# Rescheduling the hand-over from the last attention steps to the first expert chunk, across ScalarE, VectorE and TensorE

A Trainium2 kernel in raw Bass, reviewed for correctness before it was run.

## The reference

~~~python
import numpy as np
import jax
import jax.numpy as jnp
def _softmax(x, axis=-1):
    return jax.nn.softmax(x, axis=axis)
def _gelu(x):
    return jax.nn.gelu(x, approximate=True)
def _silu(x):
    return jax.nn.silu(x)
def _sigmoid(x):
    return jax.nn.sigmoid(x)
def _layernorm(x, axis=-1, eps=1e-05):
    m = jnp.mean(x, axis=axis, keepdims=True)
    v = jnp.var(x, axis=axis, keepdims=True)
    return (x - m) / jnp.sqrt(v + eps)
def _scatter_add(tgt, idx, src, axis=0):
    return tgt.at[idx].add(src)
def _segment_sum(src, seg, n):
    return jax.ops.segment_sum(src, seg, n)
kernel_name = 'mk_xattn_ffn_d1_seqx_r8_72af74'
def setup_inputs(seed: int=0):
    np.random.seed(seed)
    _w = jnp.asarray
    def _rec_inputs():
        import jax
        import jax.numpy as jnp
        _rk = jax.random.key(seed)
        x = -9.806e-05 + 1 * jax.random.normal(jax.random.fold_in(_rk, 1), (4, 512, 128), jnp.float32)
        _lenS = 512 - jax.random.randint(jax.random.fold_in(_rk, 7), (4,), 0, max(1, 512 // 4) + 1, jnp.int32)
        _lenS2 = 77 - jax.random.randint(jax.random.fold_in(_rk, 8), (4,), 0, max(1, 77 // 4) + 1, jnp.int32)
        _ctx_1024P = jax.random.normal(jax.random.fold_in(_rk, 11), (4, 16, 128), jnp.float32)
        _ctx_1024c = jax.random.dirichlet(jax.random.fold_in(_rk, 511), 0.3 * jnp.ones((16,), jnp.float32), (4, 77))
        _ctx_1024t = jnp.einsum('bsk,bkd->bsd', _ctx_1024c, _ctx_1024P)
        _ctx_1024t = _ctx_1024t * jax.lax.rsqrt(jnp.mean(jnp.square(_ctx_1024t)) + 1e-12) * 0.953939
        ctx_1024 = -1.52775e-05 + 0.999936 * (_ctx_1024t + 0.3 * jax.random.normal(jax.random.fold_in(_rk, 611), (4, 77, 128), jnp.float32))
        return (x, ctx_1024)
    x, ctx_1024 = _rec_inputs()
    def _L0_xattn_setup():
        import jax, jax.numpy as jnp
        import numpy as np
        D = 128
        NUM_ITERS = 3
        EPS = 1e-06
        SCALE = D ** (-0.5)
        def rmsnorm(x, w, eps=EPS):
            return x * jax.lax.rsqrt(jnp.mean(x * x, axis=-1, keepdims=True) + eps) * w
        def gru_cell(x, h, wih, whh, bih, bhh):
            gx = x @ wih.T + bih
            gh = h @ whh.T + bhh
            xr, xz, xn = jnp.split(gx, 3, axis=-1)
            hr, hz, hn = jnp.split(gh, 3, axis=-1)
            r = jax.nn.sigmoid(xr + hr)
            z = jax.nn.sigmoid(xz + hz)
            n = jnp.tanh(xn + r * hn)
            return (1.0 - z) * n + z * h
        key = jax.random.key(seed)
        ks = jax.random.split(key, 8)
        B, K, M, d = (8, 64, 512, D)
        w_std = d ** (-0.5)
        return {'slots': jax.random.normal(ks[0], (B, K, d), jnp.float32), 'P': jax.random.normal(ks[1], (B, M, d), jnp.float32), 'Wq': jax.random.normal(ks[2], (d, d), jnp.float32) * w_std, 'Wk': jax.random.normal(ks[3], (d, d), jnp.float32) * w_std, 'Wv': jax.random.normal(ks[4], (d, d), jnp.float32) * w_std, 'gru_wih': jax.random.normal(ks[5], (3 * d, d), jnp.float32) * w_std, 'gru_whh': jax.random.normal(ks[6], (3 * d, d), jnp.float32) * w_std, 'gru_bih': jnp.zeros((3 * d,), jnp.float32), 'gru_bhh': jnp.zeros((3 * d,), jnp.float32), 'slot_norm_w': jnp.ones((d,), jnp.float32), 'input_norm_w': jnp.ones((d,), jnp.float32)}
    _L0_xattn_all = _L0_xattn_setup()
    _L0_xattn_in = {k: v for k, v in _L0_xattn_all.items() if k in ('Wq', 'Wk', 'Wv', 'gru_wih', 'gru_whh', 'gru_bih', 'gru_bhh', 'slot_norm_w', 'input_norm_w')}
    del _L0_xattn_all
    def _L0_ffn_setup():
        import jax, jax.numpy as jnp
        import numpy as np
        TOP_K = 2
        def _gelu(x):
            return jax.nn.gelu(x, approximate=False)
        key = jax.random.key(seed)
        ks = jax.random.split(key, 6)
        B, S, D, F, E = (2, 256, 128, 256, 8)
        sc_g = 1.0 / np.sqrt(D)
        def xav(k, shape, fan_in, fan_out):
            lim = np.sqrt(6.0 / (fan_in + fan_out))
            return jax.random.uniform(k, shape, jnp.float32, -lim, lim)
        return {'x': jax.random.normal(ks[0], (B, S, D), jnp.float32), 'Wg': xav(ks[1], (D, E), D, E), 'Wu': xav(ks[2], (E, D, F), D, F), 'Wd': xav(ks[3], (E, F, D), F, D), 'W1': xav(ks[4], (D, F), D, F), 'W2': xav(ks[5], (F, D), F, D)}
    _L0_ffn_all = _L0_ffn_setup()
    _L0_ffn_in = {k: v for k, v in _L0_ffn_all.items() if k in ('Wg', 'Wu', 'Wd', 'W1', 'W2')}
    del _L0_ffn_all
    return {'x': x, 'ctx_1024': ctx_1024, 'L0_xattn_Wq': _L0_xattn_in['Wq'], 'L0_xattn_Wk': _L0_xattn_in['Wk'], 'L0_xattn_Wv': _L0_xattn_in['Wv'], 'L0_xattn_gru_wih': _L0_xattn_in['gru_wih'], 'L0_xattn_gru_whh': _L0_xattn_in['gru_whh'], 'L0_xattn_gru_bih': _L0_xattn_in['gru_bih'], 'L0_xattn_gru_bhh': _L0_xattn_in['gru_bhh'], 'L0_xattn_slot_norm_w': _L0_xattn_in['slot_norm_w'], 'L0_xattn_input_norm_w': _L0_xattn_in['input_norm_w'], 'L0_ffn_Wg': _L0_ffn_in['Wg'], 'L0_ffn_Wu': _L0_ffn_in['Wu'], 'L0_ffn_Wd': _L0_ffn_in['Wd'], 'L0_ffn_W1': _L0_ffn_in['W1'], 'L0_ffn_W2': _L0_ffn_in['W2']}
def reference(x, ctx_1024, L0_xattn_Wq, L0_xattn_Wk, L0_xattn_Wv, L0_xattn_gru_wih, L0_xattn_gru_whh, L0_xattn_gru_bih, L0_xattn_gru_bhh, L0_xattn_slot_norm_w, L0_xattn_input_norm_w, L0_ffn_Wg, L0_ffn_Wu, L0_ffn_Wd, L0_ffn_W1, L0_ffn_W2):
    import jax
    import jax.numpy as jnp
    def _L0_xattn_ref(slots, P, Wq, Wk, Wv, gru_wih, gru_whh, gru_bih, gru_bhh, slot_norm_w, input_norm_w):
        import jax, jax.numpy as jnp
        import numpy as np
        D = 128
        NUM_ITERS = 3
        EPS = 1e-06
        SCALE = D ** (-0.5)
        def rmsnorm(x, w, eps=EPS):
            return x * jax.lax.rsqrt(jnp.mean(x * x, axis=-1, keepdims=True) + eps) * w
        def gru_cell(x, h, wih, whh, bih, bhh):
            gx = x @ wih.T + bih
            gh = h @ whh.T + bhh
            xr, xz, xn = jnp.split(gx, 3, axis=-1)
            hr, hz, hn = jnp.split(gh, 3, axis=-1)
            r = jax.nn.sigmoid(xr + hr)
            z = jax.nn.sigmoid(xz + hz)
            n = jnp.tanh(xn + r * hn)
            return (1.0 - z) * n + z * h
        Pn = rmsnorm(P, input_norm_w)
        k_proj = Pn @ Wk.T
        v_proj = Pn @ Wv.T
        for _ in range(NUM_ITERS):
            sn = rmsnorm(slots, slot_norm_w)
            q_proj = sn @ Wq.T
            scores = jnp.einsum('bkd,bmd->bkm', q_proj, k_proj) * SCALE
            attn = jax.nn.softmax(scores, axis=-2)
            attn = attn / (jnp.sum(attn, axis=-1, keepdims=True) + EPS)
            updates = jnp.einsum('bkm,bmd->bkd', attn, v_proj)
            slots = gru_cell(updates, slots, gru_wih, gru_whh, gru_bih, gru_bhh)
        return slots
    def _L0_ffn_ref(x, Wg, Wu, Wd, W1, W2):
        import jax, jax.numpy as jnp
        import numpy as np
        TOP_K = 2
        def _gelu(x):
            return jax.nn.gelu(x, approximate=False)
        B, S, D = x.shape
        E = Wu.shape[0]
        T = B * S
        xt = x.reshape(T, D)
        probs = jax.nn.softmax(xt @ Wg, axis=-1)
        topv, topi = jax.lax.top_k(probs, TOP_K)
        topv = topv / jnp.sum(topv, axis=-1, keepdims=True)
        cw = jnp.zeros((T, E), x.dtype).at[jnp.arange(T)[:, None], topi].set(topv)
        h = _gelu(jnp.einsum('td,edf->tef', xt, Wu))
        y = jnp.einsum('tef,efd->ted', h, Wd)
        moe = jnp.einsum('ted,te->td', y, cw)
        shared = _gelu(xt @ W1) @ W2
        return (shared + moe).reshape(B, S, D)
    x = x + _L0_xattn_ref(_layernorm(x, axis=-1), ctx_1024, L0_xattn_Wq, L0_xattn_Wk, L0_xattn_Wv, L0_xattn_gru_wih, L0_xattn_gru_whh, L0_xattn_gru_bih, L0_xattn_gru_bhh, L0_xattn_slot_norm_w, L0_xattn_input_norm_w)
    x = x + _L0_ffn_ref(_layernorm(x, axis=-1), L0_ffn_Wg, L0_ffn_Wu, L0_ffn_Wd, L0_ffn_W1, L0_ffn_W2)
    return x
_drawn_inputs = setup_inputs
def setup_inputs(seed=0):
    import zlib
    import numpy as np
    out = dict(_drawn_inputs(seed))
    spreads = {'L0_xattn_gru_bih': (0.0, 0.1),
     'L0_xattn_gru_bhh': (0.0, 0.1),
     'L0_xattn_slot_norm_w': (1.0, 0.2),
     'L0_xattn_input_norm_w': (1.0, 0.2)}
    factors = {}
    for name, (base, spread) in spreads.items():
        noise = np.random.default_rng([zlib.crc32(name.encode()), seed]).standard_normal(out[name].shape)
        drawn = base * np.exp(spread * noise) if base else spread * noise
        out[name] = jnp.asarray(drawn.astype(out[name].dtype))
    for name, factor in factors.items():
        out[name] = (out[name] * factor).astype(out[name].dtype)
    return out
~~~

## The kernel before

This version passed the check below.

Parts that the change does not touch are left out, as marked.

~~~python
import concourse.bass as bass
from concourse import mybir
from contextlib import ExitStack
def slot_attention_moe_kernel(nc: bass.Bass, x, ctx_in, Wq, Wk, Wv, Wih, Whh, bih, bhh,
                              slot_w, input_w, Wg, Wu, Wd, W1, W2, out):
    fp32 = mybir.dt.float32
    f32r = mybir.dt.float32r
    ALU = mybir.AluOpType
    ACT = mybir.ActivationFunctionType
    AX = mybir.AxisListType
    B, S, D = x.shape
    M = ctx_in.shape[1]
    E, _, F = Wu.shape
    P = 128
    NT = S // P
    ROUNDS = 3
    STEPS = ROUNDS * B
    LAST = STEPS - B
    SCALE = float(D) ** -0.5
    RMS_EPS, SUM_EPS, LN_EPS = 1e-6, 1e-6, 1e-5
    FH = F // P
    NF = (E + 1) * FH
    NX = E * FH
    GATES = 3 * D
    NQ = 2 * NT
    WCOLS = 2 * NF * P
    WPART = WCOLS // LAST
    ROUTE = 9
    LAG = 4
    UPR, GR, HLR = 3, 3, 6
    VLOW = [0, 1, 3, 6, 9, 13, 16]
    GLOW = [f for f in range(NF) if f not in VLOW]
    ctx = ExitStack()
    with ctx:
        def sb(name, shape, dt=fp32):
            return ctx.enter_context(nc.sbuf_tensor(name, shape, dt))
        def sem(name):
            return ctx.enter_context(nc.semaphore(name))
# ... lines 39 to 130 left out
        bank = [ctx.enter_context(nc.psum_tensor(f"bank{i}", [P, S], fp32)) for i in range(8)]
        SMALL, SCORE, RMSB, SUMB, RB, ZB, HNB, XNB = bank
        VALS = [bank[4], bank[5], bank[7], bank[4]]
        T, MID, Y = bank[1], bank[2], bank[7]
        UP = [bank[0], bank[3], bank[4]]
        CB = [bank[5], bank[6]]
# ... lines 137 to 194 left out
        def _(pool):
# ... lines 196 to 209 left out
            def low_half(s, b):
                pool.wait_ge(hi_ready, s + 1)
                nc.gpsimd.tensor_tensor(in_lo[:, b * S:(b + 1) * S], h_t[:, b, :],
                                        in_hi[:, b * S:(b + 1) * S].bitcast(fp32), ALU.subtract).then_inc(lo_ready, 1)
            def body(k, b, lo):
                on = lambda first, last: lo is None or first <= lo <= last
                if on(-2, STEPS - 3):
# ... lines 217 to 243 left out
            ln_pow(B, 0)
            def difference(s):
                pool.wait_ge(n_act, s + 1)
                pool.wait_ge(zd_ready, s)
                b = s % B
                nc.gpsimd.tensor_tensor(diff[:], h_t[:, b, :], nn[:, b % 2, :], ALU.subtract).then_inc(diff_ready, 1)
            difference(STEPS - 2)
            def chunk(c, static):
                for f in GLOW:
                    if f == 8 and static == 0:
# ... lines 254 to 264 left out
        def _(act):
# ... lines 266 to 276 left out
            def first_slots(b):
                act.wait_ge(ln_turned, b + 1)
                nc.scalar.activation(h_t[:, b, :], bank[6 + b % 2][:], ACT.Copy).then_inc(ln_copied, 1)
            def square(s, b, lo):
                if lo is None or lo >= B:
                    act.wait_ge(h_ready, s - B + 1)
                else:
                    act.wait_ge(ln_copied, s + 1)
                nc.scalar.activation(sq[:, b % 2, :], h_t[:, b, :], ACT.Square).then_inc(sq_ready, 1)
# ... lines 286 to 294 left out
            def body(k, b, lo, fill=lambda: None):
                on = lambda first, last: lo is None or first <= lo <= last
                if on(0, STEPS - 1):
                    act.wait_ge(attn_ready, k + 1)
# ... lines 299 to 302 left out
                    nc.scalar.activation(expo[:, p, :], score[:, p, :], ACT.Exp, bias=nmax[:, p:p + 1],
                                         scale=ctx_rms[:, (b + 1) % B:(b + 1) % B + 1],
                                         accum_out=esum[:, p:p + 1]).then_inc(exp_ready, 1)
                if on(-2, STEPS - 3):
                    high_half((b + 2) % B)
                fill()
                if on(1, STEPS - 1):
                    candidate(k - 1, (b - 1) % 2)
                if on(0, STEPS - 1):
                    if on(1, STEPS - 1):
                        act.wait_ge(rn_ready, k)
                    act.wait_ge(hn_done, k + 1)
                    nc.scalar.activation(hn[:], HNB[:], ACT.Identity, scale=0.5, bias=half_b[:, 2:3]).then_inc(hn_act, 1)
                    act.wait_ge(r_done, k + 1)
                    nc.scalar.activation(tr[:], RB[:], ACT.Tanh, scale=0.5, bias=half_b[:, 0:1]).then_inc(r_act, 1)
                    act.wait_ge(z_done, k + 1)
                    nc.scalar.activation(tz[:, b % 2, :], ZB[:], ACT.Tanh, scale=0.5, bias=half_b[:, 1:2]).then_inc(z_act, 1)
                if on(-2, STEPS - 3):
                    act.wait_ge(rms_spread, k + 3)
                    nc.scalar.activation(rms_b[:], RMSB[0:M, :], ACT.Copy).then_inc(rms_copied, 1)
                if on(0, STEPS - 4):
                    square(k + 3, (b + 3) % B, None if lo is None else lo + 3)
            def context_sums():
                act.wait_ge(in_ctx, 16)
                for b in range(B):
                    nc.scalar.activation(ctx_sq[:, b * D:(b + 1) * D], ctx_tok[:, b, :], ACT.Square,
                                         accum_out=ctx_ss[:, b:b + 1]).then_inc(ctx_squared, 1)
                first_slots(1)
                square(1, 1, 1)
            def first_values():
                act.wait_ge(pads_zeroed, 1)
# ... lines 334 to 342 left out
            square(0, 0, 0)
            body(-2, (-2) % B, -2, context_sums)
            act.wait_ge(gru_turned, 2)
            nc.scalar.activation(whh_hi[:], bank[5][:, 0:GATES], ACT.Copy).then_inc(whh_hi_ready, 1)
            act.wait_ge(valw_done, 1)
            nc.scalar.activation(val_w[:], bank[3][:, 0:GATES], ACT.Copy, scale=cols[:, 7:8]).then_inc(valw_ready, 1)
            act.wait_ge(ctx_rstd, 1)
            body(-1, (-1) % B, -1, first_values)
            vals_high(3)
            act.wait_ge(pads_zeroed, 2)
            act.wait_ge(bias_ready, 1)
            body(0, 0, 0, lambda: first_slots(3))
            with act.Fori(1, LAST - B + 2, B) as i:
                for j in range(B):
                    body(i + j, (1 + j) % B, None)
            def expert_input(b):
                act.wait_ge(ln_turned, B + b + 1)
                nc.scalar.activation(xn_t[:], MID[:], ACT.Copy).then_inc(ln_copied, 1)
                nc.scalar.activation(in_hi[:, bass.ds(b * S, S)], MID[:], ACT.Copy).then_inc(xn_hi_ready, 1)
            def first_input():
                nc.scalar.activation(warm[:], ones[:], ACT.Gelu)
                expert_input(0)
            for k in range(LAST + 1, STEPS - 1):
                body(k, k % B, k)
            body(STEPS - 1, (STEPS - 1) % B, STEPS - 1, first_input)
            def gap(b):
                act.wait_ge(gap_arg, b + 1)
                nc.scalar.activation(tgap[:], arg[:], ACT.Tanh).then_inc(gap_ready, 1)
            def hidden_high(c, f, wrapped):
                if f >= FH:
                    act.wait_ge(scaled, NX * c + f - FH + 1)
                if f >= HLR or wrapped:
                    act.wait_ge(down_done, NF * c + f - HLR + 1)
                if f == 0 and not wrapped:
                    act.wait_ge(xn_done, STEPS)
                src = gc if f >= FH else g
                nc.scalar.activation(g_hi[:, f % HLR, :], src[:, f % GR, :], ACT.Copy).then_inc(g_hi_ready, 1)
            def copy_y(c):
                act.wait_ge(down_done, NF * (c + 1))
                nc.scalar.activation(y_t, Y[:], ACT.Copy).then_inc(y_copied, 1)
            def chunk(c, static):
                for f in range(NF):
                    if f == 3 and static == 0:
                        gap(0)
                        candidate(STEPS - 1, (STEPS - 1) % 2)
                    if f == LAG and static != 0:
                        copy_y(c - 1)
                    if f == 9 and static != B - 1:
                        expert_input(c + 1)
                    if f == 15 and static != B - 1:
                        gap(c + 1)
                    if GR <= f < GR + FH:
                        act.wait_ge(v_lo_ready, len(VLOW) * c + f - GR + 1)
                    if f == 17 and static != B - 1:
                        act.wait_ge(cw_turned, c + 2)
                    act.wait_ge(up_done, NF * c + f + 1)
                    nc.scalar.activation(g[:, f % GR, :], UP[f % UPR][:], ACT.Gelu).then_inc(gelu_done, 1)
                    if f:
                        if f == 1 or f == 2:
                            act.wait_ge(gelu_done, NF * c + f)
                        hidden_high(c, f - 1, static != 0)
# ... lines 404 to 413 left out
        def _(dve):
# ... lines 415 to 422 left out
            nc.vector.tensor_copy(sel[:], sel_sum[:].unsqueeze(2).broadcast_to([2 * NQ, NQ, P])).then_inc(sel_ready, 1)
            def rows_at(b, j):
                return x_tok[:, bass.ds(b * NT + j, 1), :].rearrange("p o d -> p (o d)")
            def ln_spread(slot, b):
                for j in range(NT):
                    nc.vector.bn_stats(bn[:, slot, j, :], rows_at(b, j)).then_inc(ln_stats, 1)
            def ln_gather(slot):
                for j in range(NT):
                    nc.vector.bn_aggr(mv[:, slot, j, :], bn[:, slot, j, :]).then_inc(ln_mv, 1)
            def ln_args(n, slot):
                dve.wait_ge(ln_mv, NT * (n + 1))
                nc.vector.tensor_scalar(var_e[:, slot, :], mv[:, slot, :, 1], LN_EPS, None, ALU.add).then_inc(ln_var, 1)
            def ln_stat(n, slot, b):
                ln_spread(slot, b)
                dve.wait_ge(ln_stats, NT * (n + 1))
                ln_gather(slot)
                ln_args(n, slot)
            def normalise(n, slot, b, turned):
                dve.wait_ge(ln_rstd, n + 1)
                if turned is not None:
# ... lines 443 to 462 left out
            def vals_low(b):
# ... lines 464 to 466 left out
                nc.vector.scalar_tensor_tensor(vals_lo[0:M, b, :], VALS[b][0:M, 0:GATES], ctx_rms[:, b:b + 1],
                                               vals_hi[0:M, b, :].bitcast(fp32), ALU.mult, ALU.subtract).then_inc(vals_ready, 1)
            def reset(s):
                dve.wait_ge(r_act, s + 1)
                dve.wait_ge(hn_act, s + 1)
                nc.vector.scalar_tensor_tensor(rn[:], tr[:], 1.0, hn[:], ALU.add, ALU.mult).then_inc(rn_ready, 1)
            def argument(s):
                dve.wait_ge(xn_done, s + 1)
                dve.wait_ge(rn_ready, s + 1)
                nc.vector.tensor_tensor(pre[:], rn[:], XNB[:], ALU.add).then_inc(pre_ready, 1)
            def difference(s, b):
                dve.wait_ge(n_act, s + 1)
                nc.vector.tensor_tensor(diff[:], h_t[:, b, :], nn[:, b % 2, :], ALU.subtract).then_inc(diff_ready, 1)
            def scaled_difference(s, b):
                dve.wait_ge(diff_ready, s + 1)
                nc.vector.scalar_tensor_tensor(zd[:], tz[:, b % 2, :], 1.0, diff[:], ALU.add, ALU.mult).then_inc(zd_ready, 1)
            def new_slots(s, b):
                dve.wait_ge(zd_ready, s + 1)
                nc.vector.scalar_tensor_tensor(h_t[:, b, :], zd[:], 0.5, nn[:, b % 2, :],
                                               ALU.mult, ALU.add).then_inc(h_ready, 1)
# ... lines 487 to 492 left out
            def weights(s, p):
                nc.vector.scalar_tensor_tensor(attn[:], expo[:, p, :], rsum[:, p:p + 1], SUMB[0:M, :],
                                               ALU.mult, ALU.mult).then_inc(attn_ready, 1)
            def row_arguments():
                dve.wait_ge(ln_stats, NT * (B + 1))
                ln_gather(0)
                ln_args(B, 0)
            def body(k, b, lo, fills=()):
                on = lambda first, last: lo is None or first <= lo <= last
                fill = lambda i: fills[i]() if i < len(fills) and fills[i] else None
                if on(0, STEPS - 1):
                    dve.wait_ge(sum_spread, k + 1)
# ... lines 505 to 507 left out
                    weights(k, b % 2)
                if lo == -1:
                    dve.wait_ge(scores_done, 1)
                    dve.wait_ge(rms_copied, 1)
                if on(-1, STEPS - 2):
                    p = (b + 1) % 2
                    bn_ = (b + 1) % B
                    nc.vector.tensor_tensor_reduce(out=score[:, p, :], in0=SCORE[0:M, :], in1=rms_b[:], scale=1.0,
                                                   scalar=-3.0e38, op0=ALU.mult, op1=ALU.max,
                                                   accum_out=smax[:, p:p + 1]).then_inc(score_ready, 1)
                    if lo == -1:
                        dve.wait_ge(ctx_rstd, 1)
                    dve.wait_ge(score_ready, k + 2)
                    nc.vector.tensor_scalar(nmax[:, p:p + 1], smax[:, p:p + 1], ctx_rms[:, bn_:bn_ + 1], -1.0,
                                            ALU.mult, ALU.mult).then_inc(nmax_ready, 1)
                if lo == STEPS - 1:
                    row_arguments()
                if on(1, STEPS - 1):
                    reset(k - 1)
                fill(0)
                if on(-2, STEPS - 3):
                    dve.wait_ge(sq_summed, k + 3)
                    nc.vector.tensor_scalar(stat[:, 0:NT], SMALL[:, 0:NT], 1.0 / D, RMS_EPS,
                                            ALU.mult, ALU.add).then_inc(rms_arg, 1)
                if on(1, LAST):
                    if lo is None or lo == 1:
                        dve.wait_ge(in_ffn, 64)
                    part = bass.ds((k - 1) * WPART, WPART)
                    nc.vector.tensor_scalar(w_hi[:, part], w_ffn[:, part], 1.0, None, ALU.mult).then_inc(w_hi_ready, 1)
                if on(-1, STEPS - 2):
                    p = (b + 1) % 2
                    dve.wait_ge(exp_ready, k + 2)
                    nc.vector.reciprocal(rsum[:, p:p + 1], esum[:, p:p + 1]).then_inc(rsum_ready, 1)
                if on(0, STEPS - 1):
                    weights_low(k, b % 2, lo == 0)
                if on(1, STEPS - 1):
                    argument(k - 1)
                fill(1)
                if on(-1, STEPS - 2):
                    dve.wait_ge(attn_summed, k + 2)
                    nc.vector.tensor_scalar(stat[:, NT:NQ], SMALL[:, NT:NQ], SUM_EPS, None, ALU.add).then_inc(sum_arg, 1)
                    dve.wait_ge(sum_arg, k + 2)
                    nc.vector.reciprocal(fac[:, NT:NQ], stat[:, NT:NQ]).then_inc(sum_ready, 1)
                if on(-2, STEPS - 2):
                    if on(-2, STEPS - 3):
                        dve.wait_ge(rms_ready, k + 3)
                    if on(-1, STEPS - 2):
                        dve.wait_ge(sum_ready, k + 2)
                    else:
                        dve.wait_ge(fac_set, 1)
                    nc.vector.tensor_copy(fac_hl[:, 0:NQ], fac[:]).then_inc(fac_hi, 1)
                    dve.wait_ge(fac_hi, k + 3)
                    nc.vector.tensor_tensor(fac_hl[:, NQ:2 * NQ], fac[:], fac_hl[:, 0:NQ].bitcast(fp32),
                                            ALU.subtract).then_inc(fac_split, 1)
                if on(1, STEPS - 2):
                    difference(k - 1, (b - 1) % B)
                if on(-2, STEPS - 2):
                    dve.wait_ge(fac_turned, k + 3)
                    nc.vector.tensor_copy(fac_row[:], SMALL[0:2 * NQ, P:2 * P]).then_inc(row_ready, 1)
                if on(1, STEPS - 2):
                    scaled_difference(k - 1, (b - 1) % B)
                    new_slots(k - 1, (b - 1) % B)
                fill(2)
            def context_means():
                normalise(1, 1, 1, None)
                dve.wait_ge(ctx_squared, B)
                nc.vector.tensor_scalar(ctx_ms[:], ctx_ss[:], 1.0 / D, RMS_EPS, ALU.mult, ALU.add).then_inc(ctx_mean, 1)
            split_keys()
            body(-2, (-2) % B, -2, (None, context_means))
            dve.wait_ge(in_x[2], 16)
            ln_stat(2, 0, 2)
            def second_norm():
                dve.wait_ge(whh_hi_ready, 1)
                nc.vector.tensor_tensor(whh_lo[:], bank[5][:, 0:GATES], whh_hi[:].bitcast(fp32),
                                        ALU.subtract).then_inc(whh_ready, 1)
                normalise(2, 0, 2, 1)
            def first_values():
                nc.vector.tensor_tensor(half_b[:, 0:2], cols[:, 0:2], cols[:, 3:5], ALU.add).then_inc(bias_sum, 1)
                nc.vector.tensor_copy(half_b[:, 2:3], cols[:, 5:6]).then_inc(bias_sum, 1)
                dve.wait_ge(in_x[3], 16)
                ln_spread(1, 3)
                vals_low(0)
                dve.wait_ge(bias_sum, 2)
                nc.vector.tensor_scalar(half_b[:], half_b[:], 0.5, None, ALU.mult).then_inc(bias_ready, 1)
            def last_norm():
                vals_low(3)
                normalise(3, 1, 3, 2)
            body(-1, (-1) % B, -1, (second_norm, first_values))
            dve.wait_ge(ln_stats, NT * B)
            ln_gather(1)
            vals_low(1)
            ln_args(3, 1)
            vals_low(2)
            body(0, 0, 0, (last_norm,))
            with dve.Fori(1, LAST - B + 2, B) as i:
                for j in range(B):
                    body(i + j, (1 + j) % B, None)
            def residual(b, turned=T):
                dve.wait_ge(h_turned, b + 1)
                nc.vector.tensor_tensor(x_tok[:, b * NT:(b + 1) * NT, :], x_tok[:, b * NT:(b + 1) * NT, :],
                                        turned[:].rearrange("p (j d) -> p j d", d=D), ALU.add).then_inc(x1_ready, 1)
            def input_low(b):
                dve.wait_ge(xn_hi_ready, b + 1)
# ... lines 611 to 613 left out
            def compare_logits(b):
                own = lg[:].unsqueeze(3).broadcast_to([P, NT, E, E])
                other = lg[:].unsqueeze(2).broadcast_to([P, NT, E, E])
                dve.wait_ge(logits_done, b + 1)
                nc.vector.tensor_copy(lg[:], T[:, 0:NT * E].rearrange("p (j e) -> p j e", e=E)).then_inc(route, 1)
                dve.wait_ge(route, ROUTE * b + 1)
                nc.vector.tensor_tensor(eq[:], other, own, ALU.is_equal).then_inc(route, 1)
                nc.vector.tensor_tensor(gt[:], other, own, ALU.is_gt).then_inc(route, 1)
            def break_ties(b):
                flat = lambda t: t[:].rearrange("p j e f -> p j (e f)")
                dve.wait_ge(route, ROUTE * b + 2)
                nc.vector.tensor_tensor(flat(tie), flat(eq), earlier[:].rearrange("p e f -> p (e f)").unsqueeze(1)
                                        .broadcast_to([P, NT, E * E]), ALU.mult).then_inc(route, 1)
                dve.wait_ge(route, ROUTE * b + 4)
                nc.vector.tensor_tensor(flat(ahead), flat(tie), flat(gt), ALU.add).then_inc(route, 1)
            def sum_of_two(b):
                dve.wait_ge(route, ROUTE * b + 5)
                nc.vector.reduce_sum(rank[:], ahead[:], AX.X).then_inc(route, 1)
                dve.wait_ge(route, ROUTE * b + 6)
                nc.vector.scalar_tensor_tensor(top[:], rank[:], 1.5, lg[:], ALU.is_lt, ALU.mult).then_inc(route, 1)
                nc.vector.tensor_scalar(half_top[:], rank[:], 1.5, 0.5, ALU.is_lt, ALU.mult).then_inc(route, 1)
                dve.wait_ge(route, ROUTE * b + 7)
                nc.vector.reduce_sum(pair[:], top[:], AX.X).then_inc(route, 1)
                dve.wait_ge(route, ROUTE * b + 9)
                nc.vector.scalar_tensor_tensor(arg[:], pair[:].unsqueeze(2).broadcast_to([P, NT, E]), -0.5, lg[:],
                                               ALU.mult, ALU.add).then_inc(gap_arg, 1)
# ... lines 640 to 644 left out
                    dve.wait_ge(cw_turned, b)
                nc.vector.tensor_copy(cw_hl[:, :, 0, :], cw[:]).then_inc(cw_chain, 1)
                dve.wait_ge(cw_chain, 2 * b + 2)
                nc.vector.tensor_tensor(cw_hl[:, :, 1, :], cw[:], cw_hl[:, :, 0, :].bitcast(fp32),
                                        ALU.subtract).then_inc(cw_split, 1)
            def weight_rows(b):
                dve.wait_ge(cw_turned, b + 1)
                nc.vector.tensor_scalar(cw_row[:, bass.ds(b * S, S)], MID[0:2 * E, :], 1.0, None,
                                        ALU.mult).then_inc(cwrow_ready, 1)
            def row_statistics():
                dve.wait_ge(x1_ready, 1)
                ln_spread(0, 0)
            for k in range(LAST + 1, STEPS - 2):
                body(k, k % B, k)
            body(STEPS - 2, (STEPS - 2) % B, STEPS - 2, (lambda: residual(0, MID), row_statistics))
            body(STEPS - 1, (STEPS - 1) % B, STEPS - 1, (lambda: normalise(B, 0, 0, 3), lambda: residual(1)))
            input_low(0)
            dve.wait_ge(x1_ready, 2)
            ln_spread(0, 1)
            dve.wait_ge(mask_ready, 1)
            compare_logits(0)
            break_ties(0)
            sum_of_two(0)
            reset(STEPS - 1)
            weigh_experts(0, True)
            argument(STEPS - 1)
            weight_rows(0)
            def store(c):
                dve.wait_ge(y_turned, c + 1)
                own = bass.ds(c * NT, NT)
                nc.vector.tensor_tensor(y_out[:, own, :], x_tok[:, own, :], T[:].rearrange("p (j d) -> p j d", d=D),
                                        ALU.add).then_inc(y_added, 1)
            def low_half(c, f):
                dve.wait_ge(g_hi_ready, NF * c + f + 1)
                src = gc if f >= FH else g
                nc.vector.tensor_tensor(g_lo[:, f % HLR, :], src[:, f % GR, :], g_hi[:, f % HLR, :].bitcast(fp32),
                                        ALU.subtract).then_inc(v_lo_ready, 1)
            def between(c, f, static):
                last, prepare = STEPS - 1, static != B - 1
                if static == 0:
                    if f == 3:
                        scaled_difference(last - 1, (last - 1) % B)
                    if f == 5:
                        new_slots(last - 1, (last - 1) % B)
                    if f == 7:
                        residual(2)
                    if f == 10:
                        scaled_difference(last, last % B)
                    if f == 14:
                        new_slots(last, last % B)
                    if f == 17:
                        residual(3)
                else:
                    if f == 5:
                        store(c - 1)
                    if prepare and f in (0, 3):
                        if f == 0:
                            dve.wait_ge(x1_ready, B)
                        for j in range(NT // 2) if f == 0 else range(NT // 2, NT):
                            nc.vector.bn_stats(bn[:, 0, j, :], rows_at(c + 1, j)).then_inc(ln_stats, 1)
                if not prepare:
                    return
                if f == 4:
                    ln_gather(0)
                    ln_args(B + c + 1, 0)
                if f == 6:
                    normalise(B + c + 1, 0, c + 1, B + c + 1)
                if f == 9:
                    input_low(c + 1)
                if f == 11:
                    compare_logits(c + 1)
                if f == 12:
                    break_ties(c + 1)
                if f == 13:
                    sum_of_two(c + 1)
                if f == 15:
                    weigh_experts(c + 1, False)
            def chunk(c, static):
                for f in range(NF):
                    if f >= FH:
                        e = (f - FH) // FH
                        if f == 4 and static != B - 1:
                            dve.wait_ge(ln_stats, NT * (B + c + 2))
                        if f % FH == 0:
                            dve.wait_ge(cw_spread, E * c + e + 1)
                        if f < FH + GR:
                            if static != 0:
                                prior = NF - GR + f % GR
                                if prior in VLOW:
                                    dve.wait_ge(v_lo_ready, len(VLOW) * (c - 1) + VLOW.index(prior) + 1)
                                else:
                                    dve.wait_ge(g_lo_ready, len(GLOW) * (c - 1) + GLOW.index(prior) + 1)
                        elif f - GR in VLOW:
                            dve.wait_ge(v_lo_ready, len(VLOW) * c + VLOW.index(f - GR) + 1)
                        else:
                            dve.wait_ge(g_lo_ready, len(GLOW) * c + GLOW.index(f - GR) + 1)
                        dve.wait_ge(gelu_done, NF * c + f + 1)
# ... lines 742 to 752 left out
        def _(pe):
# ... lines 754 to 791 left out
            idle(bank[7], 4)
            def body(k, b, lo, fills=()):
                on = lambda first, last: lo is None or first <= lo <= last
                fill = lambda i: fills[i]() if i < len(fills) and fills[i] else None
# ... lines 796 to 864 left out
                if on(0, STEPS - 1):
                    if on(1, STEPS - 1):
                        pe.wait_ge(pre_ready, k)
                    if lo == 0:
                        pe.wait_ge(ln_copied, B)
                    context(XNB, 2, True).then_inc(xn_done, 1)
# ... lines 871 to 880 left out
            def fourth_slots():
                pe.wait_ge(vals_ready, 3)
                turn_norm(3, 1, bank[7])
            body(-2, (-2) % B, -2, (None, lambda: idle(bank[7], 4), lambda: turn_norm(1, 1, bank[7])))
            turn_gru(1)
            pe.wait_ge(in_wv, 16)
            pe.wait_ge(wih_ready, 1)
            nc.tensor.matmul(bank[3][:, 0:GATES], wv_nat[:], wih_t[:], start=True, stop=True).then_inc(valw_done, 1)
            idle(bank[4], 4)
            body(-1, (-1) % B, -1, (first_values, lambda: turn_norm(2, 0, bank[6]), fourth_values))
            pe.wait_ge(vals_ready, 2)
            pe.wait_ge(ln_copied, 3)
            body(0, 0, 0, (None, fourth_slots))
            with pe.Fori(1, LAST - B + 2, B) as i:
                for j in range(B):
                    body(i + j, (1 + j) % B, None)
            def turn_h(b, dst=T):
                pe.wait_ge(h_ready, STEPS - B + b + 1)
                if b == 0:
                    pe.wait_ge(rms_copied, STEPS)
                elif b == 1:
                    pe.wait_ge(score_ready, STEPS)
                elif b == 2:
                    pe.wait_ge(route, 1)
                else:
                    pe.wait_ge(route, ROUTE + 1)
                for j in range(NT):
                    last = nc.tensor.transpose(dst[:, j * P:(j + 1) * P], h_t[:, b, j * P:(j + 1) * P], ident[:])
                last.then_inc(h_turned, 1)
            def logits(b):
                pe.wait_ge(xn_hi_ready, b + 1)
                for j in range(NT):
                    last = nc.tensor.matmul(T[:, j * E:(j + 1) * E], xn_t[:, j * P:(j + 1) * P], wg_sb[:],
                                            start=True, stop=True)
                last.then_inc(logits_done, 1)
            def turn_weights(b):
                pe.wait_ge(cw_split, b + 1)
                for j in range(NT):
                    last = nc.tensor.transpose(MID[0:2 * E, j * P:(j + 1) * P],
                                               cw_hl[:, j, :, :].rearrange("p a e -> p (a e)").bitcast(fp32), ident[:])
                last.then_inc(cw_turned, 1)
            def up(c, f, first):
                own = bass.ds(c * S, S)
                n = slice(f * P, (f + 1) * P)
                if f == 0:
                    pe.wait_ge(xn_lo_ready, c + 1)
                if f >= FH and f % FH == 0:
                    e = f // FH - 1
                    if e == 0:
                        if not first:
                            pe.wait_ge(cwrow_ready, c + 1)
                            pe.wait_ge(scaled, NX * c)
                    else:
                        if e >= 2 or not first:
                            pe.wait_ge(scaled, NX * c + FH * (e - 1))
                if f >= UPR or not first:
                    pe.wait_ge(gelu_done, NF * c + f - UPR + 1)
                split_mm(UP[f % UPR][:], w_hi[:, n], w_lo[:, n], in_hi[:, own], in_lo[:, own]).then_inc(up_done, 1)
                if f >= FH and f % FH == 0 and not (first and f <= 2 * FH):
                    spread_weights(c, f // FH - 1)
            def spread_weights(c, e):
                nc.tensor.matmul(CB[e % 2][:], sel[:, e, :], cw_row[:, bass.ds(c * S, S)],
                                 start=True, stop=True).then_inc(cw_spread, 1)
            def down(c, f, static):
                if f in VLOW:
                    pe.wait_ge(v_lo_ready, len(VLOW) * c + VLOW.index(f) + 1)
                else:
                    pe.wait_ge(g_lo_ready, len(GLOW) * c + GLOW.index(f) + 1)
                if f == 0 and static != 0:
                    pe.wait_ge(y_copied, c)
                n = slice((NF + f) * P, (NF + f + 1) * P)
# ... lines 952 to 958 left out
            def chunk(c, static):
                ahead_too = static != B - 1
                for f in range(NF):
                    if f + LAG < NF:
                        up(c, f + LAG, static == 0)
                    elif ahead_too:
                        up(c + 1, f + LAG - NF, False)
                    if f == 0 and static == 0:
                        pe.wait_ge(cwrow_ready, 1)
                        pe.wait_ge(z_act, STEPS)
                        pe.wait_ge(hn_act, STEPS)
                        spread_weights(0, 0)
                        spread_weights(0, 1)
                        pe.wait_ge(pre_ready, STEPS)
                    down(c, f, static)
                    if f == 1 and static != 0:
                        turn_y(c - 1)
                    if f == 4 and static == 0:
                        turn_h(2)
                    if f == 5 and ahead_too:
                        turn_norm(B + c + 1, 0, MID)
                    if f == 8 and ahead_too:
                        if static == 0:
                            pe.wait_ge(x1_ready, 3)
                        else:
                            pe.wait_ge(y_added, c)
                        logits(c + 1)
                    if f == 14 and static == 0:
                        turn_h(3)
                    if f == 13 and ahead_too:
                        turn_weights(c + 1)
            for k in range(LAST + 1, STEPS - 2):
                body(k, k % B, k)
            turn_h(0, MID)
            body(STEPS - 2, (STEPS - 2) % B, STEPS - 2)
            def first_norm():
                turn_h(1)
                pe.wait_ge(x1_ready, 1)
                turn_norm(B, 0, MID)
            def first_logits():
                pe.wait_ge(in_wg, 16)
                pe.wait_ge(x1_ready, 2)
                logits(0)
            body(STEPS - 1, (STEPS - 1) % B, STEPS - 1, (None, first_norm, first_logits))
            pe.wait_ge(w_lo_ready, LAST)
            up(0, 0, True)
            up(0, 1, True)
            pe.wait_ge(r_act, STEPS)
            up(0, 2, True)
            up(0, 3, True)
            turn_weights(0)
            chunk(0, 0)
            with pe.Fori(1, B - 1) as c:
                chunk(c, None)
            chunk(B - 1, B - 1)
            turn_y(B - 1)
_INS = ['x', 'ctx_1024', 'L0_xattn_Wq', 'L0_xattn_Wk', 'L0_xattn_Wv', 'L0_xattn_gru_wih', 'L0_xattn_gru_whh',
        'L0_xattn_gru_bih', 'L0_xattn_gru_bhh', 'L0_xattn_slot_norm_w', 'L0_xattn_input_norm_w',
        'L0_ffn_Wg', 'L0_ffn_Wu', 'L0_ffn_Wd', 'L0_ffn_W1', 'L0_ffn_W2']
_OUTS = [((4, 512, 128), 'float32')]
def kernel(**inputs):
# ... lines 1020 to 1025 left out
    for name in _INS:
        a = _np.ascontiguousarray(inputs[name])
        arrays[f"in_{name}_dram"] = a
        args.append(nc.dram_tensor(f"in_{name}_dram", a.shape, _mybir.dt.from_np(a.dtype), kind="ExternalInput").ap())
    for i, (shape, dtype) in enumerate(_OUTS):
        dt = _mybir.dt.from_np(_np.dtype(dtype))
        args.append(nc.dram_tensor(f"out_{i}_dram", shape, dt, kind="ExternalOutput").ap())
# ... lines 1033 to 1036 left out
~~~

## The change

The change shortens the critical path from the last attention steps into the expert FFN. Batch 0's layernorm arguments are computed one step earlier, and the Gelu table is loaded one step earlier. The slot update of step STEPS-3 and the residual of batch 1 are moved off that path, to after the first expert input and into chunk 0. The later slot updates, transposes and residuals shift by a few sub-steps of chunk 0, and the waits on bank T are rewired to the new order.

~~~diff
--- before.py
+++ after.py
@@ -314,8 +314,10 @@
                     act.wait_ge(hn_done, k + 1)
                     nc.scalar.activation(hn[:], HNB[:], ACT.Identity, scale=0.5, bias=half_b[:, 2:3]).then_inc(hn_act, 1)
                     act.wait_ge(r_done, k + 1)
                     nc.scalar.activation(tr[:], RB[:], ACT.Tanh, scale=0.5, bias=half_b[:, 0:1]).then_inc(r_act, 1)
+                    if lo == STEPS - 1:
+                        act.wait_ge(zd_ready, k - 1)
                     act.wait_ge(z_done, k + 1)
                     nc.scalar.activation(tz[:, b % 2, :], ZB[:], ACT.Tanh, scale=0.5, bias=half_b[:, 1:2]).then_inc(z_act, 1)
                 if on(-2, STEPS - 3):
                     act.wait_ge(rms_spread, k + 3)
@@ -358,14 +360,14 @@
             def expert_input(b):
                 act.wait_ge(ln_turned, B + b + 1)
                 nc.scalar.activation(xn_t[:], MID[:], ACT.Copy).then_inc(ln_copied, 1)
                 nc.scalar.activation(in_hi[:, bass.ds(b * S, S)], MID[:], ACT.Copy).then_inc(xn_hi_ready, 1)
-            def first_input():
+            def load_table():
                 nc.scalar.activation(warm[:], ones[:], ACT.Gelu)
-                expert_input(0)
-            for k in range(LAST + 1, STEPS - 1):
+            for k in range(LAST + 1, STEPS - 2):
                 body(k, k % B, k)
-            body(STEPS - 1, (STEPS - 1) % B, STEPS - 1, first_input)
+            body(STEPS - 2, (STEPS - 2) % B, STEPS - 2, load_table)
+            body(STEPS - 1, (STEPS - 1) % B, STEPS - 1, lambda: expert_input(0))
             def gap(b):
                 act.wait_ge(gap_arg, b + 1)
                 nc.scalar.activation(tgap[:], arg[:], ACT.Tanh).then_inc(gap_ready, 1)
             def hidden_high(c, f, wrapped):
@@ -519,11 +521,9 @@
                         dve.wait_ge(ctx_rstd, 1)
                     dve.wait_ge(score_ready, k + 2)
                     nc.vector.tensor_scalar(nmax[:, p:p + 1], smax[:, p:p + 1], ctx_rms[:, bn_:bn_ + 1], -1.0,
                                             ALU.mult, ALU.mult).then_inc(nmax_ready, 1)
-                if lo == STEPS - 1:
-                    row_arguments()
-                if on(1, STEPS - 1):
+                if on(1, STEPS - 2):
                     reset(k - 1)
                 fill(0)
                 if on(-2, STEPS - 3):
                     dve.wait_ge(sq_summed, k + 3)
@@ -539,8 +539,10 @@
                     dve.wait_ge(exp_ready, k + 2)
                     nc.vector.reciprocal(rsum[:, p:p + 1], esum[:, p:p + 1]).then_inc(rsum_ready, 1)
                 if on(0, STEPS - 1):
                     weights_low(k, b % 2, lo == 0)
+                if lo == STEPS - 1:
+                    reset(k - 1)
                 if on(1, STEPS - 1):
                     argument(k - 1)
                 fill(1)
                 if on(-1, STEPS - 2):
@@ -558,14 +560,18 @@
                     nc.vector.tensor_copy(fac_hl[:, 0:NQ], fac[:]).then_inc(fac_hi, 1)
                     dve.wait_ge(fac_hi, k + 3)
                     nc.vector.tensor_tensor(fac_hl[:, NQ:2 * NQ], fac[:], fac_hl[:, 0:NQ].bitcast(fp32),
                                             ALU.subtract).then_inc(fac_split, 1)
-                if on(1, STEPS - 2):
+                if lo == STEPS - 2:
+                    row_arguments()
+                elif on(1, STEPS - 3):
                     difference(k - 1, (b - 1) % B)
                 if on(-2, STEPS - 2):
                     dve.wait_ge(fac_turned, k + 3)
                     nc.vector.tensor_copy(fac_row[:], SMALL[0:2 * NQ, P:2 * P]).then_inc(row_ready, 1)
-                if on(1, STEPS - 2):
+                if lo == STEPS - 2:
+                    difference(k - 1, (b - 1) % B)
+                elif on(1, STEPS - 3):
                     scaled_difference(k - 1, (b - 1) % B)
                     new_slots(k - 1, (b - 1) % B)
                 fill(2)
             def context_means():
@@ -656,20 +662,20 @@
                 ln_spread(0, 0)
             for k in range(LAST + 1, STEPS - 2):
                 body(k, k % B, k)
             body(STEPS - 2, (STEPS - 2) % B, STEPS - 2, (lambda: residual(0, MID), row_statistics))
-            body(STEPS - 1, (STEPS - 1) % B, STEPS - 1, (lambda: normalise(B, 0, 0, 3), lambda: residual(1)))
+            body(STEPS - 1, (STEPS - 1) % B, STEPS - 1, (lambda: normalise(B, 0, 0, 3),))
             input_low(0)
-            dve.wait_ge(x1_ready, 2)
-            ln_spread(0, 1)
+            scaled_difference(STEPS - 3, (STEPS - 3) % B)
             dve.wait_ge(mask_ready, 1)
             compare_logits(0)
             break_ties(0)
             sum_of_two(0)
             reset(STEPS - 1)
             weigh_experts(0, True)
             argument(STEPS - 1)
             weight_rows(0)
+            new_slots(STEPS - 3, (STEPS - 3) % B)
             def store(c):
                 dve.wait_ge(y_turned, c + 1)
                 own = bass.ds(c * NT, NT)
                 nc.vector.tensor_tensor(y_out[:, own, :], x_tok[:, own, :], T[:].rearrange("p (j d) -> p j d", d=D),
@@ -681,30 +687,37 @@
                                         ALU.subtract).then_inc(v_lo_ready, 1)
             def between(c, f, static):
                 last, prepare = STEPS - 1, static != B - 1
                 if static == 0:
-                    if f == 3:
+                    if f == 2:
+                        residual(1)
+                    if f == 5:
                         scaled_difference(last - 1, (last - 1) % B)
-                    if f == 5:
+                    if f == 8:
                         new_slots(last - 1, (last - 1) % B)
-                    if f == 7:
-                        residual(2)
                     if f == 10:
                         scaled_difference(last, last % B)
                     if f == 14:
+                        residual(2)
+                    if f == 16:
                         new_slots(last, last % B)
                     if f == 17:
                         residual(3)
-                else:
-                    if f == 5:
-                        store(c - 1)
-                    if prepare and f in (0, 3):
-                        if f == 0:
-                            dve.wait_ge(x1_ready, B)
-                        for j in range(NT // 2) if f == 0 else range(NT // 2, NT):
-                            nc.vector.bn_stats(bn[:, 0, j, :], rows_at(c + 1, j)).then_inc(ln_stats, 1)
+                elif f == 5:
+                    store(c - 1)
                 if not prepare:
                     return
+                if f == 3 or (f == 0 and static != 0):
+                    if static == 0:
+                        dve.wait_ge(x1_ready, 2)
+                        tiles = range(NT)
+                    elif f == 0:
+                        dve.wait_ge(x1_ready, B)
+                        tiles = range(NT // 2)
+                    else:
+                        tiles = range(NT // 2, NT)
+                    for j in tiles:
+                        nc.vector.bn_stats(bn[:, 0, j, :], rows_at(c + 1, j)).then_inc(ln_stats, 1)
                 if f == 4:
                     ln_gather(0)
                     ln_args(B + c + 1, 0)
                 if f == 6:
@@ -898,13 +911,13 @@
                 pe.wait_ge(h_ready, STEPS - B + b + 1)
                 if b == 0:
                     pe.wait_ge(rms_copied, STEPS)
                 elif b == 1:
-                    pe.wait_ge(score_ready, STEPS)
+                    pe.wait_ge(route, 1)
                 elif b == 2:
-                    pe.wait_ge(route, 1)
+                    pe.wait_ge(route, ROUTE + 1)
                 else:
-                    pe.wait_ge(route, ROUTE + 1)
+                    pe.wait_ge(x1_ready, 3)
                 for j in range(NT):
                     last = nc.tensor.transpose(dst[:, j * P:(j + 1) * P], h_t[:, b, j * P:(j + 1) * P], ident[:])
                 last.then_inc(h_turned, 1)
             def logits(b):
@@ -972,33 +985,34 @@
                         pe.wait_ge(pre_ready, STEPS)
                     down(c, f, static)
                     if f == 1 and static != 0:
                         turn_y(c - 1)
-                    if f == 4 and static == 0:
+                    if f == 0 and static == 0:
+                        turn_h(1)
+                    if f == 10 and static == 0:
                         turn_h(2)
                     if f == 5 and ahead_too:
                         turn_norm(B + c + 1, 0, MID)
                     if f == 8 and ahead_too:
                         if static == 0:
-                            pe.wait_ge(x1_ready, 3)
+                            pe.wait_ge(x1_ready, 2)
                         else:
                             pe.wait_ge(y_added, c)
                         logits(c + 1)
-                    if f == 14 and static == 0:
+                    if f == 15 and static == 0:
                         turn_h(3)
                     if f == 13 and ahead_too:
                         turn_weights(c + 1)
             for k in range(LAST + 1, STEPS - 2):
                 body(k, k % B, k)
             turn_h(0, MID)
             body(STEPS - 2, (STEPS - 2) % B, STEPS - 2)
             def first_norm():
-                turn_h(1)
                 pe.wait_ge(x1_ready, 1)
                 turn_norm(B, 0, MID)
             def first_logits():
                 pe.wait_ge(in_wg, 16)
-                pe.wait_ge(x1_ready, 2)
+                pe.wait_ge(score_ready, STEPS)
                 logits(0)
             body(STEPS - 1, (STEPS - 1) % B, STEPS - 1, (None, first_norm, first_logits))
             pe.wait_ge(w_lo_ready, LAST)
             up(0, 0, True)
~~~

## The check

The check is the build for the chip, then a run in the instruction-level simulator with its race detector on. The run must end, and the outputs must be finite and agree with the reference within bounds. The ways it can end:

A. it passes
B. a data race: two accesses to the same memory (SBUF, PSUM or DRAM) that nothing orders, a PSUM bank conflict among them
C. a semaphore race: a wait that different increments can meet, or an increment or clear that is not ordered with a wait and can change what the wait sees
D. deadlock or hang: instructions wait on each other for ever, whether the build finds the cycle, the simulator stops, or the run times out
E. NaN or inf turns up in an output or on the way
F. wrong values: finite, but they differ from the reference by more than the check allows
G. a read of memory that was never written or still holds another tile's data, or an access out of bounds
H. the build refuses the kernel: no space, an operand or instruction that the hardware rules do not allow, or a check of the builder such as low-precision accumulation
I. the chip stops the program with an error

## The review, before the run

Numbers used: STEPS=12, B=4, NT=4, NF=18, ROUTE=9. Step 9 is STEPS-3 and has b=1, so it uses slot 1 of `tz` and `nn`. Step 11 has b=3 and uses slot 1 as well.

**`nn` slot 1 (least trusted).**
- Step 9's candidate sits in `nn[:, 1, :]`. Its last reader is `new_slots(9)`, through `nn[:, b % 2, :]`. That call used to run inside VectorE's body(10).
- It now runs after `argument(STEPS - 1)` and `weight_rows(0)`.
- The next writer of the slot is `candidate(STEPS - 1, (STEPS - 1) % 2)`, issued by ScalarE in chunk 0 at f == 3.
- That candidate consumes `pre`, so it needs pre_ready 12, which `argument(11)` gives. In the old order this also covered the slot, because `new_slots(9)` preceded `argument(11)` on VectorE. In the new order it follows, so pre_ready 12 says nothing about it.
- Other ScalarE waits before f == 3 are up_done 1 to 3, xn_done 12, gelu_done and gap_arg 1. None needs h_ready 10.
- On TensorE only `turn_h(1)` waits for h_ready 10. It comes after `down(0, 0)`, and ScalarE does not need it before the candidate.
- In the other direction, VectorE reaches `new_slots(9)` after cw_turned 1. That follows cw_split 1 and up(0, 3), and neither is ordered after the candidate.
- So the write and the read are unordered both ways. The timing is also bad: ScalarE may start the tanh once `argument(11)` finishes, while VectorE still has the 512-column `weight_rows(0)` to do. Batch 1's slots would likely mix step 9's `zd` with step 11's candidate.
- Only a slot guard inside the omitted body of `candidate` could close this. The old schedule needed none there.

**`tz` slot 1.** `scaled_difference(9)` also moved. The new `act.wait_ge(zd_ready, k - 1)` is zd_ready 10, exactly that call's increment. VectorE reaches it after `input_low(0)`, which needs xn_hi_ready 1 from the ScalarE fill earlier in the same body. This is safe and makes no cycle. The equivalent guard for `nn` is missing.

**`diff` and `zd`.** The Pool's `difference(10)` waits for zd_ready 10, so it cannot overwrite `diff` early. The diff_ready increments stay ordered through zd_ready. `scaled_difference(10)` at f == 5 follows `new_slots(9)` on VectorE, and between them `residual(1)` waits for h_turned 2, which `turn_h(1)` raises after its wait for h_ready 10. Safe.

**`tr`, `hn`, `rn`, `pre`.** The delayed `reset(10)` still gives rn_ready 11 before ScalarE overwrites `hn` and `tr`. `argument(11)` follows hn_act 12 through `reset(11)`, so it also follows candidate(10)'s read of `pre`. Safe.

**Bank T (bank 1).**
- `logits(0)` waits for score_ready 12, the last SCORE read.
- `turn_h(1)` waits for route 1, then residual(1) reads T and gives x1_ready 2.
- `logits(1)` waits for x1_ready 2, and `turn_h(2)` for route 10.
- residual(2) gives x1_ready 3, then `turn_h(3)` waits for it. Each hand-over has a matching wait.

**Deadlock.**
- residual(1) at f == 2 needs `turn_h(1)`, which needs low_half(0, 0) and `new_slots(9)`. Both can be issued earlier.
- TensorE at f == 10 waits for VectorE at f == 11, which needs up(0, 11), issued at TensorE f == 7.
- TensorE at f == 15 waits for `new_slots(11)` at VectorE f == 16, which needs up(0, 16), issued at TensorE f == 12. No cycle found.

**Layernorm counts.** `row_arguments` in body(10) follows `row_statistics`, so ln_stats 20 is reachable. Chunk 0 issues four `bn_stats` at f == 3, before the wait for 24 at f == 4. Later chunks keep the 2+2 split.

**Gelu table, shapes, numerics.** Body(11) has no Exp, so the early table load is harmless. No shape, dtype or formula changes.

Chances: A 7%, B 86%, C 1%, D 2%, E 0.5%, F 2.5%, G 0.5%, H 0.3%, I 0.2%.

Forecast: B

## The result

The version failed with a data race.

~~~text
RaceCondition: Single-core race (core 0)
READ(work) without proper synchronization with prior op WRITE(work) which is Activation instruction #140, but this READ is only synchronized with Activation instructions through #139.
Prior Instruction I-536 : ACT Activation wait:S[pre_ready]>=12 out=[dt.float32@work_set+4608:[[5120, 128], [1, 512]]] in=[dt.float32@pre_set:[[512, 128], [1, 512]], dt.float32@cols_set+2:[[8, 128], [1, 1]], 1, 0] func=ActivationFunctionType.Tanh  update:S[n_act]++1
Current Instruction I-1424 : DVE TensorScalarPtr wait:S[zd_ready]>=10 out=[dt.float32@h_t_set+512:[[2048, 128], [1, 512]]] in=[dt.float32@zd_set:[[512, 128], [1, 512]], 0.5, dt.float32@work_set+4608:[[5120, 128], [1, 512]]] op0=AluOpType.mult reverse0=False op1=AluOpType.add reverse1=False apply_transpose=False is_tensor_scalar_addr=False is_scalar_tensor_tensor=True is_tensor_tensor_scan=False negate_second_output=False  update:S[h_ready]++1
~~~

## The repair

A later version passed the same check. Against the failing version:

~~~diff
--- before.py
+++ after.py
@@ -666,21 +666,21 @@
             body(STEPS - 1, (STEPS - 1) % B, STEPS - 1, (lambda: normalise(B, 0, 0, 3),))
             input_low(0)
             scaled_difference(STEPS - 3, (STEPS - 3) % B)
             dve.wait_ge(mask_ready, 1)
             compare_logits(0)
             break_ties(0)
             sum_of_two(0)
             reset(STEPS - 1)
             weigh_experts(0, True)
+            new_slots(STEPS - 3, (STEPS - 3) % B)
+            weight_rows(0)
             argument(STEPS - 1)
-            weight_rows(0)
-            new_slots(STEPS - 3, (STEPS - 3) % B)
             def store(c):
                 dve.wait_ge(y_turned, c + 1)
                 own = bass.ds(c * NT, NT)
                 nc.vector.tensor_tensor(y_out[:, own, :], x_tok[:, own, :], T[:].rearrange("p (j d) -> p j d", d=D),
                                         ALU.add).then_inc(y_added, 1)
             def low_half(c, f):
                 dve.wait_ge(g_hi_ready, NF * c + f + 1)
                 src = gc if f >= FH else g
                 nc.vector.tensor_tensor(g_lo[:, f % HLR, :], src[:, f % GR, :], g_hi[:, f % HLR, :].bitcast(fp32),
~~~

## Why

**The slot.** Step 9 (STEPS-3) and step 11 (STEPS-1) are both odd, so both keep their candidate in `nn[:, 1, :]`. Step 9's candidate is last read by `new_slots(9)`, through `nn[:, b % 2, :]`. The next writer is ScalarE's `candidate(STEPS - 1, (STEPS - 1) % 2)` at f == 3 of chunk 0. Its instruction waits on `S[pre_ready]>=12`, which `argument(STEPS - 1)` on VectorE satisfies.

**The old order.** `new_slots(9)` stood at the end of VectorE's body(10), well before `argument(11)`. The pre_ready increment therefore also told ScalarE that slot 1 had been read. No wait names the slot; program order on VectorE carried this guarantee. A second path ran through TensorE: `turn_h(1)`, with its wait for h_ready 10, stood before `turn_norm(B, 0, MID)`, and ScalarE's `expert_input(0)` waits for ln_turned B + 1, which `turn_norm` appears to raise (its body is left out). The change moves `turn_h(1)` behind `down(0, 0)`, so that path is gone too.

**The new order.** The change narrows the in-body call to `elif on(1, STEPS - 3)` and places the call for step 9 after the last body. VectorE then runs, in this order:

- `argument(STEPS - 1)`
- `weight_rows(0)`
- `new_slots(STEPS - 3, (STEPS - 3) % B)`

pre_ready reaches 12 at the first of these. From then on ScalarE may write slot 1 while VectorE still has to read it.

Before that write, the printed ScalarE code has no wait that depends on `new_slots(9)`. Its first wait on a chunk-0 `low_half`, the v_lo_ready wait at f == 3, stands after the candidate. In the other direction, `new_slots(9)` waits only for zd_ready 10, and `weight_rows(0)` for cw_turned 1. Neither follows the candidate.

**The message.**
- The write waits for `S[pre_ready]>=12`, is a Tanh and increments `n_act`. That is step 11's candidate.
- The read waits for `S[zd_ready]>=10`, writes `h_t_set+512` and increments `h_ready`. With s + 1 = 10 and a batch stride of 512, that is `new_slots(9)` on batch 1.
- Both touch `work_set+4608`, which is therefore `nn[:, 1, :]`.
- VectorE was synchronised only through Activation #139, and the write is #140. In the printed code the activation just before the candidate is `gap(0)`. The message does not name #139.
- The write is the prior operation, so in this run it came before the read it should have followed.

**The repair.** The line that cures the fault is `new_slots(STEPS - 3, (STEPS - 3) % B)` moved ahead of `argument(STEPS - 1)`. The read then again precedes the increment that releases the writer. This is a real cure, because step 9's candidate is consumed before it can be replaced, and the repaired version passed the same check.

`weight_rows(0)` touches neither `nn` nor `pre`. Its place before `argument` changes when pre_ready and cwrow_ready rise, not the order of the two accesses to `nn`. Moving `new_slots(9)` alone above `argument(11)` should be enough (not run). A ScalarE wait for h_ready 10 before the candidate would also order the pair (not run).

**Unrelated lines.** The repair leaves every other edit of the change as it was, among them:

- the `zd_ready` guard on `tz`
- the later `reset`
- the earlier `row_arguments` and Gelu load
- the rewired waits on bank T
- the new `bn_stats` placement

The first of these guards the twin hazard on `tz` slot 1. No such guard was added for `nn`.

**Not settled.** The run stopped at the race, so no output was compared. How far batch 1 would have been off is not shown.

## On a chip

Very likely it would do harm: the candidate of step 11 can overwrite `nn[:, 1, :]` before VectorE reads step 9's value, and batch 1 would then get wrong slots, with nothing in the printed kernel to report it. This rests on the code and on the Trainium skill's "Trainium Architecture — The Big Picture", which says the engines run in parallel and that unsynchronised access to the same memory is a real hazard. No chip run is shown, so which engine wins there is not measured.

## The review in hindsight

The review named the fault and its letter. The deciding step was to reduce both step numbers to a slot parity and then ask what had kept the old read before the new write. The answer was: "In the old order this also covered the slot, because `new_slots(9)` preceded `argument(11)` on VectorE. In the new order it follows, so pre_ready 12 says nothing about it."

It then closed the alternatives by listing ScalarE's other waits before f == 3, and checked the opposite direction as well. It noted that the change guarded `tz` slot 1 but not `nn` slot 1, which share the same parity.

Its one reservation, a possible slot guard inside the omitted body of `candidate`, was fair. The run settled it: nothing ordered the pair. Its timing guess also fits, since the tool lists the Tanh write as the prior operation. No real flaw shows in the step that decided the forecast.

## What to carry to other kernels

When an operation is moved later in one engine's program, list every buffer it reads and find what holds back each buffer's next writer on another engine. If that is a semaphore raised by a later instruction of the same engine, moving the read past the increment removes that protection, even where no wait is edited. Look also for paths through a third engine whose waits the change moves. With alternating slots, reduce the step numbers to a slot first. If one slot of a pair of buffers gets a new guard, check the other buffers of the same parity.
